# A change to a kernel

A Trainium2 kernel in raw Bass. Each change is traced through the code before it is run; then its result is given, and at the end why.

## The inputs

From the reference program:

~~~python
kernel_name = 'mk_gps_d1_gnn_r16_3d0857'
~~~

The reference program's inputs, by name, type and shape:

~~~text
x: float32 [3125, 256]
src: int32 [100000]
dst: int32 [100000]
edge_attr_3: float32 [100000, 3]
L0_gnn_W1: float32 [256, 259]
L0_gnn_b1: float32 [256]
L0_gnn_W2: float32 [256, 512]
L0_mix_Wq: float32 [4, 256, 256]
L0_mix_Wk: float32 [4, 256, 256]
L0_mix_Wv: float32 [4, 256, 256]
L0_mix_Wo: float32 [4, 256, 256]
L0_mix_bo: float32 [4, 256]
L0_mix_ln1_g: float32 [4, 256]
L0_mix_ln1_b: float32 [4, 256]
L0_mix_W1: float32 [4, 256, 1024]
L0_mix_b1: float32 [4, 1024]
L0_mix_W2: float32 [4, 1024, 256]
L0_mix_b2: float32 [4, 256]
L0_mix_ln2_g: float32 [4, 256]
L0_mix_ln2_b: float32 [4, 256]
L0_ffn_gate_w: float32 [256, 16]
L0_ffn_gate_b: float32 [16]
L0_ffn_w1: float32 [16, 256, 512]
L0_ffn_b1: float32 [16, 512]
L0_ffn_w2: float32 [16, 512, 256]
L0_ffn_b2: float32 [16, 256]
L0_ffn_gamma: float32 [256]
L0_ffn_beta: float32 [256]
~~~

## The kernel

This version passes the check below. Parts that the changes do not touch are left out, as marked.

~~~python
import concourse.bass as bass
from concourse import mybir
from contextlib import ExitStack
INPUTS = ['x', 'src', 'dst', 'edge_attr_3', 'L0_gnn_W1', 'L0_gnn_b1', 'L0_gnn_W2',
          'L0_mix_Wq', 'L0_mix_Wk', 'L0_mix_Wv', 'L0_mix_Wo', 'L0_mix_bo', 'L0_mix_ln1_g', 'L0_mix_ln1_b',
          'L0_mix_W1', 'L0_mix_b1', 'L0_mix_W2', 'L0_mix_b2', 'L0_mix_ln2_g', 'L0_mix_ln2_b',
          'L0_ffn_gate_w', 'L0_ffn_gate_b', 'L0_ffn_w1', 'L0_ffn_b1', 'L0_ffn_w2', 'L0_ffn_b2',
          'L0_ffn_gamma', 'L0_ffn_beta']
def build(nc, x, src, dst, edge_attr, gnn_W1, gnn_b1, gnn_W2,
          Wq, Wk, Wv, Wo, bo, ln1_g, ln1_b, W1, b1, W2, b2, ln2_g, ln2_b,
          gate_w, gate_b, ew1, eb1, ew2, eb2, gamma, beta, out):
    f32, f32r, bf16, i32 = mybir.dt.float32, mybir.dt.float32r, mybir.dt.bfloat16, mybir.dt.int32
    ALU, ACT, AX = mybir.AluOpType, mybir.ActivationFunctionType, mybir.AxisListType
    ds = bass.ds
    N, D = x.shape
    T = 125
    NT = N // T
    GT = 5
    NG = NT // GT
    KD = D // 128
    L = Wq.shape[0]
    H, DH = 8, D // 8
    FF = W1.shape[2]
    NF = FF // 128
# ... lines 25 to 32 left out
    NS = E // SE
    EP = 100
    EC = NS // EP
    NPAIR = NS + NT - 1
    PG = 2
    NEG = NPAIR // PG
    PQ = NPAIR // EC
    AC = EC * ST
    ROUNDS = -(-NS * NT // NPAIR)
    EA = 3
    NE, F = ew1.shape[0], ew1.shape[2]
    NFE = F // 128
    SL = 128
    SPLIT = ((0, 112), (112, T))
    MT = (2 * N + NE * (SL - 1)) // SL
# ... lines 48 to 57 left out
    with ExitStack() as ctx:
        def sb(name, shape, dt=f32):
            return ctx.enter_context(nc.sbuf_tensor(name, shape, dt))
# ... lines 61 to 65 left out
        def sem(name):
            return ctx.enter_context(nc.semaphore(name))
        X = sb("X", [T, NT * D])
        agg = sb("agg", [T, NT * D])
        ident = sb("ident", [128, 128])
# ... lines 71 to 89 left out
        inv_tile = over("inv_tile", [T, 2, NT, 2 * MT], bf16)
        PAD = PC[0][1] * T
        TTW = GT * T + 1
        TT = sb("TT", [128, KD, TTW])
        xT_all = over("xT", [128, 2, KD, 128], f32)
        xT_room = sb("xT_room", [128, 2 * KD * 128])
        QT = sb("QT", [128, KD, GT * T])
        V5 = sb("V5", [T, GT, KD, 129])
# ... lines 98 to 104 stand in the diff
        mvA = sb("mvA", [T, NT, 2])
        stdA = sb("stdA", [T, NT])
# ... lines 107 to 148 left out
        rounds_i = sb("rounds_i", [1, 1], i32)
        bank = [pb(f"bank{i}", [128, 512]) for i in range(8)]
        edge_bank, sum_bank = (bank[1], bank[2]), bank[3]
        RING = [bank[4], bank[6], bank[7]]
        ROW = [bank[5], bank[0]]
        SC = hid[:, :, :].rearrange("p f n -> p (f n)")
# ... lines 155 to 193 left out
        tok_p = sb("tok_p", [T, 1])
        tok_t = sb("tok_t", [T, NT])
# ... lines 196 to 205 left out
        iota_e = sb("iota_e", [T, NE])
# ... lines 207 to 213 left out
        NTE, GTE = NT * NE, GT * NE
        sel12 = router[:, 0:2 * NTE]
# ... lines 216 to 229 stand in the diff
        XB = 4
        W1e = [W1_s[:, :, F * i:F * i + F] for i in range(2)] + [
# ... lines 232 to 238 stand in the diff
        hT = [QT[:, i, 0:NFE * SL].rearrange("p (c n) -> p c n", n=SL) for i in range(2)]
        yo = [sb("yo0", [128, D])[:, :], eT[:, 1, D:2 * D]]
# ... lines 241 to 247 left out
        chosen = agg[:, 0:NT * MT].bitcast(bf16).rearrange("p (k t m) -> p k t m", k=2, m=MT)
# ... lines 249 to 252 left out
        consts, cdep, wparts_done, ws_done, wT_T, wT_cp = (sem(n) for n in ("consts", "cdep", "wparts_done", "ws_done", "wT_T", "wT_cp"))
# ... lines 254 to 273 left out
        b_stat, b_aggr, b_std, b_rstd = (sem(n) for n in ("b_stat", "b_aggr", "b_std", "b_rstd"))
        l_init, k_max, m_new, nb_done, cd_done, m_cp, corr_done = (sem(n) for n in (
            "l_init", "k_max", "m_new", "nb_done", "cd_done", "m_cp", "corr_done"))
        cn_done, rk_done = sem("cn_done"), sem("rk_done")
        q_max, q_exp, q_sum, q_rec, q_norm = (sem(n) for n in ("q_max", "q_exp", "q_sum", "q_rec", "q_norm"))
        edges_done, x_added, zn_made = sem("edges_done"), sem("x_added"), sem("zn_made")
        c_ss, c_nrm, c_rn, c_y, c_stat, c_aggr, c_std, c_rstd = (sem(n) for n in (
# ... lines 281 to 286 stand in the diff
        y_out, row_made, w_made, w_slots, y_sum = (sem(n) for n in ("y_out", "row_made", "w_made", "w_slots", "y_sum"))
        sum_out = [sem(f"sum_out{i}") for i in range(2)]
        rows_back = [sem(f"rows_back{g}") for g in range(NG)]
        f_n, out_done = sem("f_n"), sem("out_done")
# ... lines 291 to 296 left out
        LNU = 2 * KD
        RING_GA = 4 + LNU + GT
        RP = ((0, 2), (2, 3), (3, 5))
        NRP = len(RP)
# ... lines 301 to 308 left out
        RING_E, ROW_E = RING_C + 3 * NRP * NG, ROW_C + (NRP + 1) * NG
        ring_x = [RING_C + 2 * NRP * g + NRP * max(g - 2, 0) for g in range(NG)]
        ring_agg = [u + NRP for u in ring_x]
        ring_z = [ring_agg[g + 2] + NRP if g + 2 < NG else RING_E - NRP * (NG - g) for g in range(NG)]
        row_out = [ROW_C + NRP * g + max(g - 1, 0) for g in range(NG)]
        row_gate = [row_out[g + 2] - 1 if g + 2 < NG else ROW_E - (NG - g) for g in range(NG)]
# ... lines 315 to 324 stand in the diff
            return ring_k(l, NG) + RING_MP + sum(RING_GP[:g])
        def row_k(l, g):
            return ROW_A + l * ROW_L + g * ROW_GA
# ... lines 328 to 334 stand in the diff
            return 3 + NG + sum(1 + (n + 2 < NG) for n in range(g))
# ... lines 336 to 364 left out
        def pe_edges(ge, group, s, first=False):
# ... lines 366 to 392 left out
        def dve_edges(e, ge, group, s, first=False, last=False):
# ... lines 394 to 425 left out
        def sp_attr(ge, e, s, first=False):
# ... lines 427 to 467 left out
        def pool_tables_a(r):
# ... lines 469 to 477 left out
        def pe_tables(r):
# ... lines 479 to 487 left out
        def act_tables(r):
            nc.scalar.wait_ge(t_T, r * 3 + 1)
            nc.scalar.activation(blk_row[0:1, :], bank[6][0:1, 0:NPAIR], ACT.Copy).then_inc(t_cp, 1)
            for n, (b, to) in enumerate(((1, src_T), (3, dst_T))):
                nc.scalar.wait_ge(t_T, r * 3 + 2 + n)
                for c in range(EC):
                    nc.scalar.activation(to[:, ST * PQ * c:ST * PQ * (c + 1)].rearrange("p (q i) -> p i q", i=ST),
                                         bank[b + c][0:ET, 0:ST * PQ].rearrange("p (i q) -> p i q", i=ST), ACT.Copy).then_inc(t_cp, 1)
        def sp_tables(r):
            by_tile = attr_d.rearrange("(c q) i r e -> c i q (r e)", q=PQ)
            for c in range(AC):
                nc.sync.wait_ge(a_split, r * (4 * AC) + 4 * c + 4)
                for i in range(3):
                    nc.sync.dma_start(by_tile[c // ST, c % ST][:, 9 * i * ET:9 * (i + 1) * ET],
# ... lines 502 to 510 stand in the diff
                    first(r)
                    if middle is not None:
                        with eng.Fori(1, NEG - 1) as e:
                            middle(e, r * NEG + e)
                    last(r)
        block = ctx.enter_context(nc.Block())
        @block.sync
        def _(sp):
# ... lines 519 to 552 left out
            def load(dst_ap, src_ap, s):
                sp.dma_start(dst_ap, src_ap).then_inc(s, 16)
            def attr_group(group, e):
                for s in range(PG):
                    sp_attr(group * PG + s, e * PG + s, s)
# ... lines 558 to 583 left out
            for a, b in SPLIT:
                sp.dma_start(y_d[1][0:N, :].rearrange("(t p) d -> p t d", p=T)[a:b],
                             zeros[a:b, :].unsqueeze(1).to_broadcast([b - a, NT, D])).then_inc(y_out, 16)
# ... lines 587 to 592 stand in the diff
            attr_steps(EG_FIRST * PG + PG, EG_FIRST * PG + PG + ST_A)
            for l in range(L):
                attr_steps(step_k(l, 0) + (PG if l == 0 else 0), step_k(l, NG) + 1)
# ... lines 596 to 598 left out
                else:
                    sp.wait_ge(cn_done, L + 1)
# ... lines 601 to 603 left out
                attr_steps(step_k(l, NG) + 1, step_k(l + 1, 0))
                if l + 1 < L:
                    sp.wait_ge(row_full, row_k(l + 1, 0))
# ... lines 607 to 616 stand in the diff
            sp.wait_ge(ring_full, ring_x[0] + NRP)
            load_rows(XN_B[2], xn_d, 2, rows_back[2])
            sp.wait_ge(edges_done, 1)
            load_rows(X_B[3], x, 3, x_in[3])
            for i in range(2):
                sp.dma_start(y_d[i][N:N + SL, :], gam_s[:, :]).then_inc(y_out, 16)
            sp.wait_ge(ring_full, ring_x[1] + NRP)
# ... lines 624 to 629 stand in the diff
                    sp.dma_start(zn_d[g * GT * T:(g + 1) * GT * T, :].rearrange("(t p) d -> p t d", p=T)[a:b],
                                 agg[a:b, g * GT * D:(g + 1) * GT * D].rearrange("p (t d) -> p t d", d=D)).then_inc(zn_out, 16)
                for a, b in SPLIT:
                    sp.dma_start(y_d[0][g * GT * T:(g + 1) * GT * T, :].rearrange("(t p) d -> p t d", p=T)[a:b],
# ... lines 634 to 655 stand in the diff
                for i in range(2):
# ... lines 657 to 664 left out
        def _(pool):
# ... lines 666 to 682 left out
            pool.affine_select(out=hm, in_=hm, compare_op=ALU.is_ge, fill=0.0, base=DH - 1,
                               pattern=[[DH, 128 // DH], [0, DH]], channel_multiplier=-1).then_inc(consts, 1)
            pool.iota(iota_n[:, :], [[1, T]], base=0, channel_multiplier=0, allow_small_or_imprecise_dtypes=True).then_inc(consts, 1)
            pool.iota(iota_s[:, :], [[1, SL]], base=0, channel_multiplier=0, allow_small_or_imprecise_dtypes=True).then_inc(consts, 1)
            pool.iota(spare_row[:, :], [[0, 1]], base=N, channel_multiplier=1, allow_small_or_imprecise_dtypes=True).then_inc(consts, 1)
            pool.iota(tok_p[:, :], [[0, 1]], base=-T, channel_multiplier=1, allow_small_or_imprecise_dtypes=True).then_inc(consts, 1)
            pool.iota(tok_t[:, :], [[1, NT]], base=1, channel_multiplier=0, allow_small_or_imprecise_dtypes=True).then_inc(consts, 1)
# ... lines 690 to 696 stand in the diff
            pool.memset(arest[:, 3:5, :], 0.0).then_inc(zmade, 1)
            pool.memset(agg[:, :], 0.0).then_inc(consts, 1)
# ... lines 699 to 715 left out
            def gathers(e):
                for j in range(PG * ST):
                    if j % 2 == 0:
                        pool.wait_ge(z_done, e * (2 * PG) + j // 2 + 1)
# ... lines 720 to 738 stand in the diff
                if m >= XB:
                    pool.wait_ge(ring_full, RING_E + 1 + max(2 * (m - XB) - 1, 0))
                pool.indirect_dma_start(xs[m % XB], None, zn_d[:, :],
                                        bass.IndirectOffsetOnAxis(ap=slot_tok[:, m:m + 1], axis=0)).then_inc(xs_in[m % XB], 16)
# ... lines 743 to 752 left out
            for m in range(MT):
                if m + XB < MT:
                    slot_rows(m + XB)
                if m % 8 == 4 and m // 8 < NG:
                    part = tile(X, m // 8 * GT, GT).rearrange("p (t d) -> p t d", d=D)
                    pool.tensor_tensor(part, part, bet_s[0:T, :].unsqueeze(1).to_broadcast([T, GT, D]), ALU.add).then_inc(xb_done, 1)
                add_rows(m)
        @block.scalar
# ... lines 761 to 768 stand in the diff
                act.wait_ge(wT_T, 2 + i)
                act.activation(W2T[:, 2 * i:2 * i + 2, :].rearrange("p k d -> p (k d)"), bank[7 if i == 0 else 5][:, :], ACT.Copy).then_inc(wT_cp, 1)
            def std(to, var, s):
                act.activation(to, var, ACT.Sqrt, bias=epsc[0:T, :]).then_inc(s, 1)
            def features(u, loc, gain, shift):
                for pc, (a, b) in enumerate(PC):
                    for k in range(KD):
                        i = KD * pc + k
                        act.wait_ge(ring_full, u + i + 1)
                        act.activation(TT[:, k, TT_PIECES[pc]], RING[(loc + i) % 3][:, 0:(b - a) * T], ACT.Identity,
                                       bias=shift(k), scale=gain(k)).then_inc(ring_act, 1)
# ... lines 780 to 786 stand in the diff
                for j in range(GT):
                    act.wait_ge(hn_done, g * GT + j + 1)
                    act.activation(tile(X, g * GT + j), hn[:, j, :], ACT.Copy).then_inc(xcopied, 1)
                    copy_tile(g * GT + j, j, TT[:, :, j * T:(j + 1) * T], T)
            act.wait_ge(ws_done, 49)
            act.activation(Wst[:, :], bank[5][:, :].bitcast(bf16), ACT.Copy).then_inc(wT_cp, 1)
            act_tables(0)
            act.wait_ge(par_in, (4 * L + L) * 16)
            def edges(group, s):
                act_edges(group * PG + s, s)
            def both(group):
                for s in range(PG):
# ... lines 799 to 804 stand in the diff
                def ln_col(l, w, k):
# ... lines 806 to 829 left out
                for g in range(NG):
                    u0, q0 = ring_k(l, g), l * (2 * NG) + g * 2
                    for pc, (a, b) in enumerate(PC):
                        act.wait_ge(cd_done, q0 + pc + 1)
                        act.activation(corr[:, pc, :], cdiff[:, pc, :], ACT.Exp).then_inc(corr_done, 1)
# ... lines 835 to 841 stand in the diff
                    for j in range(GT):
# ... lines 843 to 859 left out
                for g in range(NG):
                    u0, e0 = ring_p(l, g), step_p(l, g)
                    for f in range(NF):
                        for pc, (a, b) in enumerate(PC):
                            u = u0 + 2 * f + pc
                            act.wait_ge(ring_full, u + 1)
                            act.activation(hid[:, f, a * T:b * T], RING[(u - RING_A) % 3][:, 0:(b - a) * T], ACT.Gelu,
                                           bias=b1_s[:, l * NF + f:l * NF + f + 1]).then_inc(ring_act, 1)
# ... lines 868 to 890 left out
            def pairs_T(u, to):
                for i, (a, b) in enumerate(RP):
                    act.wait_ge(ring_full, u + i + 1)
# ... lines 894 to 902 stand in the diff
                    for j in range(a, b):
                        act.activation(sqj[:, j, :], HLB[g % 2][:, j, :], ACT.Square, accum_out=ss[:, j:j + 1]).then_inc(c_ss, 1)
                act.wait_ge(c_ss, g * GT + GT)
                act.activation(nrm[:, :], ss[:, :], ACT.Sqrt).then_inc(c_nrm, 1)
            pairs_T(ring_agg[0], TT)
# ... lines 908 to 936 stand in the diff
                for t in range(XB):
                    expert_tile(i * XB + (1 + t), (1 + t) % XB)
            for m in range(MT - XB + 1, MT):
# ... lines 940 to 943 left out
        @block.tensor
# ... lines 945 to 951 stand in the diff
                    ins = pe.transpose(bank[6][:, 256 * k + 128 * h:256 * k + 128 * h + 128], gW1[:, h, 128 * k:128 * k + 128], ident[:, :])
# ... lines 953 to 971 left out
            def tile_T(u, loc, rows, parts=T):
                to = slot(u, loc)
# ... lines 974 to 976 left out
            def row(u, loc, products, cols=D, parts=T):
                to = row_slot(u, loc)
# ... lines 979 to 981 left out
            def rows(u, loc, i, products):
                a, b = RP[i]
                to = row_slot(u + i, loc + i)
# ... lines 985 to 1006 left out
            def edges(group, s, first=False):
                pe_edges(group * PG + s, group, s, first=first)
            def both(group, first=False):
                for s in range(PG):
                    edges(group, s, first=first and s == 0)
# ... lines 1012 to 1017 stand in the diff
                pe.wait_ge(ring_act, u - 1)
                return RING[(u - RING_A) % 3]
# ... lines 1020 to 1022 left out
            def rows_at(u, i, products, inner=None):
                a, b = RP[i]
                to = row_of(u + i)
# ... lines 1026 to 1032 left out
            def normalised_T(n, u):
                for pc, (a, b) in enumerate(PC):
                    for k in range(KD):
                        to = ring(u + KD * pc + k)
# ... lines 1037 to 1042 left out
            for l in range(L):
# ... lines 1044 to 1047 left out
                def queries_T(g):
                    pe.wait_ge(q_norm, l * NG + g + 1)
                    for j in range(GT):
                        to = ring(ring_qT(l, g) + j)
# ... lines 1052 to 1065 left out
                for g in range(NG):
                    u0, r0 = ring_k(l, g), row_k(l, g)
                    pe.wait_ge(ring_act, u0 + 1)
                    for pc, (a, b) in enumerate(PC):
                        for h in range(KD):
                            to = ring(u0 + 2 * pc + h)
                            for k in range(KD):
                                ins = pe.matmul(to[:, 0:(b - a) * T], Wk_s[:, k, 128 * h:128 * h + 128], TT[:, k, TT_PIECES[pc]],
                                                start=k == 0, stop=k == KD - 1)
# ... lines 1075 to 1081 stand in the diff
                    for pc, (a, b) in enumerate(PC):
                        for j in range(a, b):
                            pe.wait_ge(ring_act, u0 + (2 * pc + 3))
                            to = ring(u0 + LNU + 4 + j)
# ... lines 1086 to 1089 left out
                    for pc, (a, b) in enumerate(PC):
                        to = row_of(r0 + NRP + pc)
# ... lines 1092 to 1104 left out
                to = ring(uM)
# ... lines 1106 to 1121 left out
                for g in range(NG):
                    u0, e0, r2 = ring_p(l, g), step_p(l, g), row_f2(l, g)
                    for f in range(NF):
                        part = slice(128 * f, 128 * f + 128)
                        for pc, (a, b) in enumerate(PC):
                            if f == 0:
                                pe.wait_ge(ring_act, ring_h2(l, g) + (KD * pc + KD + 1))
                            to = ring(u0 + 2 * f + pc)
# ... lines 1130 to 1158 left out
            def pairs_T(u, rows):
                for i, (a, b) in enumerate(RP):
                    to = ring(u + i)
                    for k in range(KD):
                        for j in range(a, b):
                            at = (k * (b - a) + j - a) * T
                            ins = pe.transpose(to[:, at:at + T], rows(j)[:, 128 * k:128 * k + 128], ident[0:T, 0:T])
                    ins.then_inc(ring_full, 1)
            def graph_T(g):
# ... lines 1168 to 1175 stand in the diff
                pe.wait_ge(t_cp, r * 5 + 5)
                pe.sem_inc(settle_pe, 1)
                both(r * NEG, first=True)
# ... lines 1179 to 1185 stand in the diff
                pairs_T(ring_agg[g], lambda j: tile(agg, g * GT + j))
            def graph_rows(g):
                for i in range(NRP):
                    pe.wait_ge(ring_act, ring_agg[g] + i + 2)
                    rows_at(row_out[g], i, lambda j: [(QT[:, k, j * T:(j + 1) * T], W2T[:, k, :]) for k in range(KD)]
                            + [(TT[:, k, j * T:(j + 1) * T], W2T[:, KD + k, :]) for k in range(KD)])
            def gate(g):
                pe.wait_ge(zn_made, g * GT + GT)
                pairs_T(ring_z[g], lambda j: tile(agg, g * GT + j))
                to = row_of(row_gate[g])
                for j in range(GT):
                    pe.wait_ge(ring_act, ring_z[g] + pair_of(j) + 2)
                    for k in range(KD):
                        ins = pe.matmul(to[0:T, j * NE:(j + 1) * NE], eT[:, k, j * T:(j + 1) * T], gw_s[:, k, :], start=k == 0, stop=k == KD - 1)
                ins.then_inc(row_full, 1)
            def ranks(g):
                pe.wait_ge(r_mask, g + 1)
                part = slice(g * GTE, (g + 1) * GTE)
                pe.matmul(bank[1][0:T, part], tri[:, :], mask[:, part], start=True, stop=False)
                pe.matmul(bank[1][0:T, part], ones[0:T, 0:T], counted[:, part], start=False, stop=True)
            for g in range(NG):
                if g:
                    graph_T(g)
                sums_T(g)
                if g >= 2:
# ... lines 1211 to 1223 stand in the diff
                    ins = pe.matmul(RING[2][:, 0:2 * MT], inv_row[:, k, t, :], inv_tile[:, k, t, :], start=k == 0 and t == 0,
                                    stop=k == 1 and t == NT - 1)
                ins.then_inc(inv_done, 1)
            def slots_T(mi, s):
                pe.wait_ge(xs_in[s], mi * 16 + 16)
                for k in range(KD):
# ... lines 1230 to 1236 stand in the diff
                                        start=k == 0, stop=k == KD - 1)
                ins.then_inc(ring_full, 1)
            def down(m, mi, s):
                pe.wait_ge(w2_in[s], mi * 32 + 32)
# ... lines 1241 to 1244 left out
            def expert_tile(m, mi, s, first=False, last=False):
                u = m * 2 + (RING_E + 1)
                pe.wait_ge(ring_act, u + 1 if first else u)
                if not last:
                    slots_T(mi + (s + 1) // XB, (s + 1) % XB)
                up(mi, s)
                if not first:
                    pe.wait_ge(ring_act, u + 1)
                    down(m - 1, mi - (s == 0), (s - 1) % XB)
# ... lines 1254 to 1271 left out
        def _(dve):
# ... lines 1273 to 1278 left out
            chain = [0]
            def link(ins):
# ... lines 1281 to 1287 stand in the diff
            link(dve.tensor_reduce(hl[:, EC:2 * EC], dt, AX.X, ALU.min))
            link(dve.tensor_tensor(above, hl[:, :].unsqueeze(2).to_broadcast([EP, 2 * EC, NT - 1]),
                                   thr[:, :].unsqueeze(1).to_broadcast([EP, 2 * EC, NT - 1]), ALU.is_ge))
# ... lines 1291 to 1362 left out
            def edges(e, group, s, first=False, last=False):
                dve_edges(e * PG + s, group * PG + s, group, s, first=first, last=last)
            def both(e, group, first=False, last=False):
                for s in range(PG):
                    edges(e, group, s, first=first and s == 0, last=last and s == PG - 1)
# ... lines 1368 to 1371 left out
            for e in range(EG_FIRST):
                both(e, e, first=e == 0)
# ... lines 1374 to 1381 stand in the diff
                dve.wait_ge(a_std, n)
# ... lines 1383 to 1385 left out
            for l in range(L):
# ... lines 1387 to 1442 left out
                for g in range(NG):
# ... lines 1444 to 1446 left out
                    for pc, (a, b) in enumerate(PC):
# ... lines 1448 to 1458 left out
                        dve.scalar_tensor_tensor(cdiff[:, pc, :], mO[:, :], SCALE, nb[:, pc, :], ALU.mult, ALU.add).then_inc(cd_done, 1)
                        dve.wait_ge(cd_done, q0 + pc + 1)
                        dve.tensor_copy(mO[:, :], mN[:, :]).then_inc(m_cp, 1)
                        for i in ((0, 1), (2,))[pc]:
                            c, d = RP[i]
# ... lines 1464 to 1470 stand in the diff
                    if g == 0 and l > 0:
                        inverse_std(NG - 2, NG, l * A_STD + 1)
                    step(eg + 1)
                    for pc in range(2):
# ... lines 1475 to 1477 left out
                        for h in range(KD):
                            ins = dve.scalar_tensor_tensor(ctxS[:, h, :], ctxS[:, h, :], corr[:, pc, h:h + 1],
# ... lines 1480 to 1505 left out
                for g in range(NG):
# ... lines 1507 to 1538 left out
                    if l + 1 < L:
                        row_stats(g, r2, 1, st5, a_stat)
# ... lines 1541 to 1548 stand in the diff
                dve_acc(r * NPAIR + (NPAIR - 1), block_of(NPAIR - 1))
            def tables(r):
# ... lines 1551 to 1557 stand in the diff
            steps = [0]
            def then(ins):
                steps[0] += 1
                ins.then_inc(r_step, 1)
                dve.wait_ge(r_step, steps[0])
# ... lines 1563 to 1594 left out
            def top_two(g):
# ... lines 1596 to 1611 left out
                for t in range(g * GT, (g + 1) * GT):
                    add = dve.tensor_tensor(counted[:, (t + 1) * NE:(t + 2) * NE], counted[:, t * NE:(t + 1) * NE],
# ... lines 1614 to 1631 left out
            then(dve.tensor_scalar(te_i[:, :], bank[1][0:T, NTE:NTE + NE], float(SL - 1), None, ALU.add))
# ... lines 1633 to 1638 stand in the diff
                                   ste[:, :].unsqueeze(1).to_broadcast([T, NT, NE]), ALU.add))
            then(dve.tensor_tensor(chosen_at.rearrange("p (k n) -> p k n", k=2), sel12.rearrange("p (k n) -> p k n", k=2),
                                   slotp.unsqueeze(1).to_broadcast([T, 2, NTE]), ALU.mult))
            then(dve.tensor_reduce(posf[:, :], chosen_at.rearrange("p (k e) -> p k e", e=NE), AX.X, ALU.add))
            dve.tensor_copy(pos[:, :], posf[:, :]).then_inc(r_pos, 1)
            dve.wait_ge(r_pos, 1)
            dve.tensor_scalar(at_i[:, :], pos[:, :], 7, None, ALU.logical_shift_right)
            then(dve.tensor_scalar(row_i[:, :], pos[:, :], SL - 1, None, ALU.bitwise_and))
# ... lines 1647 to 1652 stand in the diff
                              at_b[:, :].unsqueeze(2).to_broadcast([T, 2 * NT, MT]), ALU.is_equal).then_inc(r_split, 1)
# ... lines 1654 to 1668 stand in the diff
            dve.tensor_scalar(slot_t[:, :], slot_t[:, :], 0.0, spare_row[:, :], ALU.is_equal, ALU.mult).then_inc(row_made, 1)
            dve.wait_ge(r_exp, 1)
# ... lines 1671 to 1731 left out
~~~

## The check

Each version is built for the chip and then run in the instruction-level simulator with its race detector on. The run must end, and the outputs must be finite and agree with the reference within bounds. A version can fail by a data race, a semaphore race, a deadlock, NaN or inf, wrong values, a read of memory that it has not written, or a refusal by the build. The simulator fills memory that was never written with NaN and refuses most reads of bytes that still belong to an earlier tile.

## Change 1, to the kernel above

~~~diff
--- before.py
+++ after.py
@@ -98,7 +98,6 @@
         eT = sb("eT", [128, KD, GT * T])
         hid = sb("hid", [128, NF, GT * T])
         M_s = sb("M_s", [128, KD, D])
-        b1_all = sb("b1_all", [128, NE * NFE])
         st5 = sb("st5", [T, GT, 6])
         mv5 = sb("mv5", [T, GT, 2])
         std5 = sb("std5", [T, GT])
@@ -216,14 +215,18 @@
         mask, counted = router[:, 2 * NTE:3 * NTE], router[:, 3 * NTE:4 * NTE + NE]
         lg2, rtmp = (router[:, 4 * NTE + NE + GTE * i:4 * NTE + NE + GTE * (i + 1)] for i in range(2))
         chosen_at, slotp = SC[0:T, 0:2 * NTE], SC[0:T, 2 * NTE:3 * NTE]
-        jt = sb("jt", [T, MT])
-        ejc = SC[0:1, 3 * GT * D:3 * GT * D + MT * NE].rearrange("p (m e) -> p m e", e=NE)
         te = sb("te", [T, NE])
         ce = sb("ce", [T, NE])
         ste = sb("ste", [T, NE])
         onee = sb("onee", [T, NT])
-        ejf = sb("ejf", [1, MT])
-        ej_row = sb("ej_row", [1, MT], i32)
+        ejf = sb("ejf", [MT, 1])
+        ej_col = sb("ej_col", [MT, 1], i32)
+        ce_off = sb("ce_off", [MT, NE])
+        ej_hot = sb("ej_hot", [MT, NE])
+        ej_junk = sb("ej_junk", [MT, NE])
+        hotT = sb("hotT", [NE, MT])
+        eb1_s = SC[0:NE, 3 * GT * D:3 * GT * D + F]
+        b1_t = sb("b1_t", [128, NFE, MT])
         te_i, te_s = (sb(n, [T, NE], i32) for n in ("te_i", "te_s"))
         posf = sb("posf", [T, 2 * NT])
         pos = sb("pos", [T, 2 * NT], i32)
@@ -232,7 +235,6 @@
             SC[:, KD * F * i:KD * F * (i + 1)].rearrange("p (k f) -> p k f", f=F) for i in range(2)]
         W2e = [W2_s[:, NFE * i:NFE * i + NFE, :] for i in range(2)] + [
             SC[:, 2 * KD * F + NFE * D * i:2 * KD * F + NFE * D * (i + 1)].rearrange("p (c d) -> p c d", d=D) for i in range(2)]
-        b1e = [sb(f"b1e{i}", [128, NFE]) for i in range(XB)]
         b2e = [brow[:, D * i:D * i + D] for i in range(XB)]
         xs = [sb(f"xs{i}", [128, D])[:, :] for i in range(2)] + [TT[:, i, 0:D] for i in range(2)]
         xT = [xT_all[:, i, :, :] for i in range(2)]
@@ -281,6 +283,7 @@
             "c_ss", "c_nrm", "c_rn", "c_y", "c_stat", "c_aggr", "c_std", "c_rstd"))
         r_step, r_e21, r_exp, r_rank, r_pos, r_split, r_half = (sem(n) for n in (
             "r_step", "r_e21", "r_exp", "r_rank", "r_pos", "r_split", "r_half"))
+        r_hot = sem("r_hot")
         xb_done, ej_done, inv_done, inv_cp = sem("xb_done"), sem("ej_done"), sem("inv_done"), sem("inv_cp")
         b1_in, eb_out = sem("b1_in"), sem("eb_out")
         xs_in, w1_in, w2_in = ([sem(f"{n}_in{i}") for i in range(XB)] for n in ("xs", "w1", "w2"))
@@ -315,10 +318,10 @@
         HN_L = 3 * NT
         EG_FIRST = 2
         ST_A, ST_M = 2, 4
-        ST_K = [2, 2, 3, 2, 2]
+        ST_K = [[2, 3 - l % 2, 3, 2, 2] for l in range(L)]
         ST_P = [8, 8, 8, 8, 7]
-        ST_L = sum(ST_K) + ST_M + sum(ST_P)
-        EG_LAST = (EG_FIRST * PG + ST_A + L * ST_L) // PG
+        ST_B = [EG_FIRST * PG + ST_A + sum(sum(n) + ST_M + sum(ST_P) for n in ST_K[:l]) for l in range(L + 1)]
+        assert ST_B[L] == NPAIR
         def ring_k(l, g):
             return RING_A + l * RING_L + LNU + g * RING_GA
         def ring_p(l, g):
@@ -328,7 +331,7 @@
         def row_p(l, g):
             return row_k(l, NG) + ROW_MP + sum(ROW_GP[:g])
         def step_k(l, g):
-            return EG_FIRST * PG + ST_A + l * ST_L + sum(ST_K[:g])
+            return ST_B[l] + (sum(ST_K[l][:g]) if l < L else 0)
         def step_p(l, g):
             return step_k(l, NG) + ST_M + sum(ST_P[:g])
         def set_p(g):
@@ -502,9 +505,10 @@
                                       ATS[c % AB].rearrange("p r e -> p (r e)")).then_inc(a_out[c % AB], 16)
             for i in range(AB):
                 nc.sync.wait_ge(a_out[i], r * (len(range(i, AC, AB)) * 48) + len(range(i, AC, AB)) * 48)
-        def more_rounds(eng, tables, first, middle, last):
+        def round_count(eng):
             eng.wait_ge(rounds_done, 1)
-            rounds = eng.value_load(rounds_i[0:1, 0:1], min_val=1, max_val=ROUNDS)
+            return eng.value_load(rounds_i[0:1, 0:1], min_val=1, max_val=ROUNDS)
+        def more_rounds(eng, rounds, tables, first, middle, last):
             with eng.If(rounds > 1):
                 with eng.Fori(1, rounds) as r:
                     tables(r)
@@ -587,6 +591,7 @@
             def attr_steps(a, b):
                 for ge in range(a, b):
                     sp_attr(ge, ge, ge % PG)
+            rounds = round_count(sp)
             def load_rows(to, rows, g, done):
                 for a, b in SPLIT:
                     sp.dma_start(to[a:b, :, :], rows[g * GT * T:(g + 1) * GT * T, :].rearrange("(t p) d -> p t d", p=T)[a:b]).then_inc(done, 16)
@@ -607,10 +612,9 @@
                     weights_B(l + 1)
             sp.wait_ge(ring_full, ring_p(L - 1, NG - 1) + 2 * NF)
             load_rows(X_B[1], x, 1, x_in[1])
-            attr_steps(step_k(L, 0), NPAIR)
             sp.wait_ge(row_full, ROW_C)
             load_rows(XN_B[1], xn_d, 1, rows_back[1])
-            more_rounds(sp, sp_tables, lambda r: attr_group(r * NEG, 0), lambda e, ge: attr_group(ge, e),
+            more_rounds(sp, rounds, sp_tables, lambda r: attr_group(r * NEG, 0), lambda e, ge: attr_group(ge, e),
                         lambda r: attr_group(r * NEG + (NEG - 1), NEG - 1))
             load_rows(X_B[2], x, 2, x_in[2])
             load_rows(X_B[4], x, 4, x_in[4])
@@ -624,6 +628,8 @@
             load_rows(XN_B[3], xn_d, 3, rows_back[3])
             sp.wait_ge(ring_full, ring_x[2] + NRP)
             load_rows(XN_B[4], xn_d, 4, rows_back[4])
+            sp.wait_ge(edges_done, 1)
+            sp.dma_start(eb1_s, eb1).then_inc(b1_in, 16)
             def keep_rows(g):
                 sp.wait_ge(zn_made, g * GT + GT)
                 for a, b in SPLIT:
@@ -634,22 +640,20 @@
                                  agg[a:b, g * GT * D:(g + 1) * GT * D].rearrange("p (t d) -> p t d", d=D)).then_inc(y_out, 16)
             for g in range(NG):
                 keep_rows(g)
-            def expert_tile(m, s, first=False):
-                ex = sp.value_load(ej_row[0:1, ds(m, 1)], min_val=0, max_val=NE - 1)
-                if not first:
+            def expert_tile(m):
+                s = m % XB
+                ex = sp.value_load(ej_col[m:m + 1, 0:1], min_val=0, max_val=NE - 1)
+                if m >= XB:
                     sp.wait_ge(row_dve, m + (ROW_E + 2 - XB))
                 load(W1e[s], ew1[ds(ex, 1)].rearrange("o (k p) f -> p (o k) f", p=128), w1_in[s])
-                load(b1e[s][:, :], b1_all[:, ds(ex * NFE, NFE)], w1_in[s])
                 load(W2e[s].rearrange("p (h j) d -> p h (j d)", j=2), ew2[ds(ex, 1)].rearrange("o (h p j) d -> p (o h) (j d)", p=128, j=2), w2_in[s])
                 load(b2e[s][0:3, :], erow_d[ds(ex, 1)].rearrange("o r d -> (o r) d"), w2_in[s])
-            sp.wait_ge(b1_in, 16)
             sp.wait_ge(eb_out, 16)
             sp.wait_ge(ej_done, 1)
-            for s in range(XB):
-                expert_tile(s, s, first=True)
-            with sp.Fori(1, MT // XB) as i:
-                for s in range(XB):
-                    expert_tile(i * XB + s, s)
+            for m in range(MT):
+                if m == 2:
+                    sp.wait_ge(r_pos, 1)
+                expert_tile(m)
             for i in range(2):
                 sp.wait_ge(sum_out[i], MT // 2 * 16)
             for g in range(NG):
@@ -690,7 +694,6 @@
             pool.iota(iota_e[:, :], [[1, NE]], base=-NE, channel_multiplier=0, allow_small_or_imprecise_dtypes=True).then_inc(consts, 1)
             pool.iota(thr[:, :], [[T, NT - 1]], base=T, channel_multiplier=0, allow_small_or_imprecise_dtypes=True).then_inc(consts, 1)
             pool.iota(thr2[:, :], [[NPAIR, ROUNDS]], base=0, channel_multiplier=0, allow_small_or_imprecise_dtypes=True).then_inc(consts, 1)
-            pool.iota(jt[:, :], [[1, MT]], base=0, channel_multiplier=0, allow_small_or_imprecise_dtypes=True).then_inc(consts, 1)
             pool.iota(pid[:, :], [[PQ, EC]], base=0, channel_multiplier=1, allow_small_or_imprecise_dtypes=True).then_inc(consts, 1)
             pool.memset(brow[:, :], 0.0).then_inc(brow_z, 1)
             pool.memset(arest[:, 0:3, :], 1.0).then_inc(zmade, 1)
@@ -720,19 +723,16 @@
                     at = e * PG * ST + j
                     pool.indirect_dma_start(G[:, j, :], None, P_d[:, :],
                                             bass.IndirectOffsetOnAxis(ap=src_T[:, at:at + 1], axis=0)).then_inc(g_in[j], 16)
+            rounds = round_count(pool)
             for e in range(NEG):
                 gathers(e)
             pool.sem_inc(st_ready, NEG)
-            more_rounds(pool, pool_tables_a, pool_edges, None, lambda r: None)
+            more_rounds(pool, rounds, pool_tables_a, pool_edges, None, lambda r: None)
             for g in range(NG):
                 part = tile(X, g * GT, GT).rearrange("p (j d) -> p j d", d=D)
                 pool.wait_ge(x_in[g], 64)
                 pool.wait_ge(row_dve, row_f2(L - 1, g) + NRP + 1)
                 pool.tensor_tensor(part, part, X_B[g][:, :, :], ALU.add).then_inc(x_added, 1)
-            pool.wait_ge(r_split, 3)
-            for k in range(2):
-                pool.tensor_tensor(inv_tile[:, k, :, MT:2 * MT], chosen[:, k, :, :],
-                                   tok_t[:, :].unsqueeze(2).to_broadcast([T, NT, MT]), ALU.mult).then_inc(r_half, 1)
             pool.wait_ge(inv_done, 3)
             pool.wait_ge(late_in, 64)
             def slot_rows(m):
@@ -761,8 +761,6 @@
         def _(act):
             act.sem_inc(ring_act, 1)
             act.sem_inc(xcopied, GT)
-            with nc.allow_non_contiguous_dma(reason="short vectors to columns"):
-                act.dma_start(b1_all[:, :].rearrange("p (h j) -> p h j", j=2), eb1.rearrange("e (h p j) -> p (e h) j", p=128, j=2)).then_inc(b1_in, 16)
             act.wait_ge(wT_T, 1)
             act.activation(W1T[:, :, :].rearrange("p k d -> p (k d)"), bank[6][:, :], ACT.Copy).then_inc(wT_cp, 1)
             for i in range(2):
@@ -780,7 +778,7 @@
             def copy_tile(u, loc, to, w, parts=128):
                 act.wait_ge(ring_full, u + 1)
                 act.activation(to, RING[loc % 3][0:parts, 0:256].rearrange("p (k n) -> p k n", k=KD)[:, :, 0:w], ACT.Copy).then_inc(ring_act, 1)
-            act.wait_ge(consts, 19)
+            act.wait_ge(consts, 18)
             act.wait_ge(p_mv, NG)
             std(stdA[:, :], mvA[:, :, 1], pstd)
             for g in range(NG):
@@ -799,6 +797,7 @@
                     edges(group, s)
             for e in range(EG_FIRST):
                 both(e)
+            rounds = round_count(act)
             def step(ge):
                 act_edges(ge, ge % PG)
             for l in range(L):
@@ -835,7 +834,7 @@
                         for h in range(KD):
                             act.activation(eT[:, h, a * T:b * T], RING[(u0 + 2 * pc + h - RING_A) % 3][:, 0:(b - a) * T], ACT.Exp,
                                            bias=nb[:, pc, h:h + 1], scale=SCALE).then_inc(ring_act, 1)
-                        if pc == 0 and ST_K[g] == 3:
+                        if pc == 0 and ST_K[l][g] == 3:
                             step(step_k(l, g))
                     first_norm(u0 + 4, u0 + 4 - RING_A)
                     step(step_k(l, g + 1) - 2)
@@ -894,9 +893,7 @@
                     act.activation(to[:, :, a * T:b * T], RING[(u + i - RING_A) % 3][:, 0:KD * (b - a) * T].rearrange("p (k n) -> p k n", k=KD),
                                    ACT.Copy).then_inc(ring_act, 1)
             pairs_T(ring_x[0], QT)
-            for e in range(EG_LAST, NEG):
-                both(e)
-            more_rounds(act, act_tables, lambda r: both(r * NEG), lambda e, ge: both(ge), lambda r: both(r * NEG + (NEG - 1)))
+            more_rounds(act, rounds, act_tables, lambda r: both(r * NEG), lambda e, ge: both(ge), lambda r: both(r * NEG + (NEG - 1)))
             def lengths(g):
                 for i, (a, b) in enumerate(RP):
                     act.wait_ge(row_dve, row_out[g] + i + 2)
@@ -908,29 +905,41 @@
             for g in range(NG):
                 if g + 1 < NG:
                     pairs_T(ring_x[g + 1], QT)
+                    pairs_T(ring_agg[g + 1], TT)
+                if 1 <= g < NG - 1:
+                    pairs_T(ring_z[g - 1], eT)
                 lengths(g)
-                if g + 1 < NG:
-                    pairs_T(ring_agg[g + 1], TT)
-                if g >= 1:
+                if g == NG - 1:
                     pairs_T(ring_z[g - 1], eT)
                 act.wait_ge(c_aggr, g * GT + GT)
                 std(std5[:, :], mv5[:, :, 1], c_std)
             pairs_T(ring_z[NG - 1], eT)
             act.wait_ge(r_e21, 1)
             act.activation(e21[:, :], e21[:, :], ACT.Exp).then_inc(r_exp, 1)
+            act.wait_ge(r_split, 3)
+            act.activation(inv_tile[:, :, :, 0:MT].rearrange("p k t m -> p (k t) m"), chosen[:, :, :, :].rearrange("p k t m -> p (k t) m"),
+                           ACT.Copy, scale=tok_p[:, :]).then_inc(r_half, 1)
+            for t in range(NT):
+                ins = act.activation(inv_tile[:, 1, t, MT:2 * MT], chosen[:, 1, t, :], ACT.Copy, scale=float(t + 1))
+            ins.then_inc(r_half, 1)
+            act.wait_ge(r_hot, 1)
+            act.activation(hotT[:, :], bank[2][0:NE, 0:MT], ACT.Copy).then_inc(r_hot, 1)
+            act.wait_ge(r_hot, 3)
+            act.activation(b1_t[:, :, :].rearrange("p c m -> p (c m)"), bank[2][:, 128:128 + NFE * MT], ACT.Copy).then_inc(r_hot, 1)
+            act.wait_ge(r_hot, 4)
             def slots_T(u, s):
                 act.wait_ge(ring_full, u + 1)
                 act.activation(xT[s][:, :, :], RING[0][:, 0:KD * SL].rearrange("p (k n) -> p k n", k=KD), ACT.Copy).then_inc(ring_act, 1)
-            def hidden(u, s):
+            def hidden(u, s, m):
                 act.wait_ge(ring_full, u + 1)
                 for c in range(NFE):
-                    ins = act.activation(hT[s % 2][:, c, :], RING[1 + s % 2][:, c * SL:(c + 1) * SL], ACT.Relu, bias=b1e[s][:, c:c + 1])
+                    ins = act.activation(hT[s % 2][:, c, :], RING[1 + s % 2][:, c * SL:(c + 1) * SL], ACT.Relu, bias=b1_t[:, c, m:m + 1])
                 ins.then_inc(ring_act, 1)
             def expert_tile(m, s, last=False):
                 u = m * 2 + (RING_E + 1)
                 if not last:
                     slots_T(u, (s + 1) % 2)
-                hidden(u + (0 if last else 1), s)
+                hidden(u + (0 if last else 1), s, m)
             slots_T(RING_E, 0)
             expert_tile(0, 0)
             for i in range(MT // XB - 1):
@@ -945,7 +954,7 @@
         def _(pe):
             pe.sem_inc(s_done, 2)
             pe.sem_inc(cn_done, 1)
-            pe.wait_ge(consts, 19)
+            pe.wait_ge(consts, 18)
             pe.wait_ge(gw_in, 48)
             for k in range(KD):
                 for h in range(KD):
@@ -1012,6 +1021,7 @@
             for e in range(EG_FIRST):
                 both(e, first=e == 0)
             pe.wait_ge(brow_out, 16 + L * 16)
+            rounds = round_count(pe)
             def step(ge):
                 pe_edges(ge, ge // PG, ge % PG)
             def ring(u):
@@ -1075,7 +1085,7 @@
                             ins.then_inc(ring_full, 1)
                         for i in ((0, 1), (2,))[pc]:
                             rows_at(r0, i, lambda j: [(TT[:, k, tt_cols(j)], Wv_s[:, k, :]) for k in range(KD)])
-                        if pc == 0 and ST_K[g] == 3:
+                        if pc == 0 and ST_K[l][g] == 3:
                             step(step_k(l, g))
                     normalised_T(l * SETS + g + 1, u0 + 4)
                     step(step_k(l, g + 1) - 2)
@@ -1168,8 +1178,6 @@
                 pe.wait_ge(rows_back[g], 32)
                 pairs_T(ring_x[g], lambda j: XN_B[g][:, j, :])
             graph_T(0)
-            for e in range(EG_LAST, NEG):
-                both(e)
             pe_sums(NPAIR - 1, 1)
             pe.wait_ge(ring_act, ring_agg[0] + 1)
             def pe_first(r):
@@ -1179,7 +1187,7 @@
             def pe_last(r):
                 both(r * NEG + (NEG - 1))
                 pe_sums(r * NPAIR + (NPAIR - 1), 1)
-            more_rounds(pe, pe_tables, pe_first, lambda e, ge: both(ge), pe_last)
+            more_rounds(pe, rounds, pe_tables, pe_first, lambda e, ge: both(ge), pe_last)
             pe.wait_ge(late_in, 64)
             pe.wait_ge(edges_done, 1)
             def sums_T(g):
@@ -1211,13 +1219,20 @@
                     gate(g - 2)
                 graph_rows(g)
             gate(NG - 2)
-            for g in range(NG - 2):
+            gate(NG - 1)
+            for g in range(NG):
                 ranks(g)
-            gate(NG - 1)
-            ranks(NG - 2)
-            ranks(NG - 1)
             pe.matmul(bank[1][0:T, NTE:NTE + NE], ones[0:T, 0:T], counted[:, NTE:NTE + NE], start=True, stop=True).then_inc(r_rank, 1)
             for k in range(2):
+                if k == 0:
+                    pe.wait_ge(ej_done, 2)
+                    pe.transpose(bank[2][0:NE, 0:MT], ej_hot[:, :], ident[0:MT, 0:MT]).then_inc(r_hot, 1)
+                    pe.wait_ge(r_hot, 2)
+                    pe.wait_ge(b1_in, 16)
+                    for c in range(NFE):
+                        ins = pe.matmul(bank[2][:, 128 + c * MT:128 + (c + 1) * MT], eb1_s[:, c // 2 * 256 + c % 2:c // 2 * 256 + 256:2], hotT[:, :],
+                                        start=True, stop=True)
+                    ins.then_inc(r_hot, 1)
                 pe.wait_ge(inv_cp, k + 2)
                 pe.wait_ge(r_half, k + 1)
                 for t in range(NT):
@@ -1230,7 +1245,7 @@
                     ins = pe.transpose(RING[0][:, SL * k:SL * (k + 1)], xs[s][:, 128 * k:128 * k + 128], ident[:, :])
                 ins.then_inc(ring_full, 1)
             def up(mi, s):
-                pe.wait_ge(w1_in[s], mi * 32 + 32)
+                pe.wait_ge(w1_in[s], mi * 16 + 16)
                 for c in range(NFE):
                     for k in range(KD):
                         ins = pe.matmul(RING[1 + s % 2][:, c * SL:(c + 1) * SL], W1e[s][:, k, c // 2 * 256 + c % 2:c // 2 * 256 + 256:2], xT[s % 2][:, k, :],
@@ -1281,7 +1296,7 @@
                 chain[0] += 1
                 ins.then_inc(base_step, 1)
                 dve.wait_ge(base_step, chain[0])
-            dve.wait_ge(consts, 19)
+            dve.wait_ge(consts, 18)
             dve.wait_ge(dst_in, 16)
             dt = dst_tiles.rearrange("p (c e) -> p c e", e=SE)
             dve.tensor_reduce(hl[:, 0:EC], dt, AX.X, ALU.max)
@@ -1374,8 +1389,9 @@
             for i in range(AB):
                 dve.wait_ge(a_out[i], len(range(i, AC, AB)) * 48)
             dve.wait_ge(xn_out, 32)
+            rounds = round_count(dve)
             def step(ge):
-                edges(ge // PG, ge // PG, ge % PG)
+                edges(ge // PG, ge // PG, ge % PG, last=ge == NPAIR - 1)
             heads = lambda ap: ap.rearrange("p (h d) -> p h d", d=DH)
             all_heads = qe[:, :, :].rearrange("p j (h d) -> p (j h) d", d=DH)
             def inverse_std(a, b, n):
@@ -1464,7 +1480,7 @@
                             dve.wait_ge(row_full, r0 + i + 1)
                             dve.tensor_copy(V5[:, c:d, :, 0:128].rearrange("p j k n -> p (j k) n"),
                                             ROW[(r0 + i - ROW_A) % 2][0:T, 0:(d - c) * D].rearrange("p (k n) -> p k n", n=128)).then_inc(row_dve, 1)
-                        if pc == 0 and ST_K[g] == 3:
+                        if pc == 0 and ST_K[l][g] == 3:
                             step(eg)
                     eg = step_k(l, g + 1) - 2
                     step(eg)
@@ -1541,8 +1557,6 @@
                         row_stats(g, r2, 2, st5, a_stat)
                         aggregate(a_stat, a_aggr, l * NT + g * GT + NT, st5, mv5)
                         keep_stats(g, l * NT + g * GT + NT, a_aggr, a_mv)
-            for e in range(EG_LAST, NEG):
-                both(e, e, last=e == NEG - 1)
             dve_acc(NPAIR - 1, block_of(NPAIR - 1))
             def dve_last(r):
                 both(NEG - 1, r * NEG + (NEG - 1), last=True)
@@ -1551,7 +1565,7 @@
                 dve_tables_a(r)
                 dve_tables_b(r)
                 dve.wait_ge(t_cp, r * 5 + 5)
-            more_rounds(dve, tables, lambda r: both(0, r * NEG, first=True), lambda e, ge: both(e, ge), dve_last)
+            more_rounds(dve, rounds, tables, lambda r: both(0, r * NEG, first=True), lambda e, ge: both(e, ge), dve_last)
             dve.memset(counted[:, 0:NE], 0.0).then_inc(edges_done, 1)
             dve.wait_ge(late_in, 64)
             dve.wait_ge(edges_done, 1)
@@ -1633,6 +1647,10 @@
             then(dve.tensor_scalar(te_s[:, :], te_i[:, :], 7, None, ALU.logical_shift_right))
             then(dve.tensor_copy(te[:, :], te_s[:, :]))
             then(dve.tensor_tensor_scan(ce[:, :], onee[:, 0:NE], te[:, :], 0.0, ALU.mult, ALU.add))
+            then(dve.tensor_scalar(ce_off[:, :], ce[0:MT, :], float(-T), None, ALU.add))
+            then(dve.tensor_scalar(ej_junk[:, :], ce_off[:, :], tok_p[0:MT, :], None, ALU.is_le, ALU.add, accum_out=ejf[:, :]))
+            then(dve.tensor_scalar(ejf[:, :], ejf[:, :], float(NE - 1), None, ALU.min))
+            dve.tensor_copy(ej_col[:, :], ejf[:, :]).then_inc(ej_done, 1)
             then(dve.tensor_tensor(ste[:, :], ce[:, :], te[:, :], ALU.subtract))
             then(dve.tensor_scalar(ste[:, :], ste[:, :], float(SL), None, ALU.mult))
             then(dve.tensor_tensor(slotp.rearrange("p (t e) -> p t e", e=NE), bank[1][0:T, 0:NTE].rearrange("p (t e) -> p t e", e=NE),
@@ -1647,6 +1665,8 @@
             dve.tensor_copy(at_b[:, :], at_i[:, :]).then_inc(r_split, 1)
             dve.tensor_copy(row_b[:, :], row_i[:, :]).then_inc(r_split, 1)
             dve.wait_ge(r_split, 2)
+            then(dve.tensor_scalar(ejf[:, :], ejf[:, :], float(-NE), None, ALU.add))
+            dve.tensor_scalar(ej_hot[:, :], iota_e[0:MT, :], ejf[:, :], None, ALU.is_equal).then_inc(ej_done, 1)
             dve.wait_ge(zn_out, NG * 32)
             dve.wait_ge(y_out, NG * 32 + 64)
             dve.tensor_tensor(chosen[:, :, :, :].rearrange("p k t m -> p (k t) m"), iota_s[:, 0:MT].unsqueeze(1).to_broadcast([T, 2 * NT, MT]),
@@ -1654,15 +1674,11 @@
             def slot_rows(k):
                 dve.tensor_tensor(inv_row[:, k, :, :], iota_s[:, :].unsqueeze(1).to_broadcast([T, NT, SL]),
                                   row_b[:, k * NT:(k + 1) * NT].unsqueeze(2).to_broadcast([T, NT, SL]), ALU.is_equal).then_inc(inv_cp, 1)
+            dve.wait_ge(r_split, 3)
+            dve.tensor_tensor(inv_tile[:, 0, :, MT:2 * MT], chosen[:, 0, :, :], tok_t[:, :].unsqueeze(2).to_broadcast([T, NT, MT]),
+                              ALU.mult).then_inc(inv_cp, 1)
             slot_rows(0)
-            dve.wait_ge(r_split, 3)
-            dve.tensor_scalar(inv_tile[:, :, :, 0:MT].rearrange("p k t m -> p (k t) m"), chosen[:, :, :, :].rearrange("p k t m -> p (k t) m"),
-                              tok_p[:, :], None, ALU.mult).then_inc(inv_cp, 1)
             slot_rows(1)
-            then(dve.tensor_tensor(ejc, ce[0:1, :].unsqueeze(1).to_broadcast([1, MT, NE]),
-                                   jt[0:1, :].unsqueeze(2).to_broadcast([1, MT, NE]), ALU.is_le))
-            then(dve.tensor_reduce(ejf[:, :], ejc, AX.X, ALU.add))
-            dve.tensor_scalar(ej_row[:, :], ejf[:, :], float(NE - 1), None, ALU.min).then_inc(ej_done, 1)
             dve.wait_ge(inv_done, 2)
             then(dve.tensor_copy(slot_t[:, :], RING[2][:, MT:2 * MT]))
             dve.scalar_tensor_tensor(slot_tok[:, :], slot_t[:, :], float(T), RING[2][:, 0:MT], ALU.mult, ALU.add).then_inc(inv_done, 1)
~~~

### Trace

1. Hunks in order.
- Allocations: `b1_all`, `jt`, `ejc`, `ej_row` and `b1e` go. `ejf`, `ej_col`, `ce_off`, `ej_hot` and `ej_junk` (MT partitions), `hotT`, `eb1_s` (inside `SC`) and `b1_t` come. Semaphore `r_hot` is new.
- Steps: `ST_K` becomes per layer, `ST_B` replaces `ST_L`, and `EG_LAST` goes with its tail loops.
- `round_count` splits off the `rounds_i` read and moves it earlier on five engines.
- SP: a new `eb1` load with `b1_in`, the `b1_in` wait removed, the expert loop unrolled, and a `r_pos` wait at m=2.
- Pool: the `jt` iota and the `inv_tile` products leave.
- ACT: the `b1_all` DMA leaves, the graph tail is reordered, and `inv_tile`, `hotT` and `b1_t` work is added.
- PE: gate/ranks order changes, a transpose and matmuls go into `bank[2]`, and the `w1_in` count changes.
- DVE: the tile-expert computation moves early, and `inv_cp` order changes.

2. Counts of `consts`. One incrementing iota goes (`jt`), and the waits in ACT, PE and DVE go 19 to 18. This closes.

3. Step counts. NT = 25 (five groups of `GT = 5`). `NPAIR = NS + NT - 1`, with NS = 100·EC, gives 224 for EC = 2. `ST_B[0]` = 4+2 = 6. Even layers hold 12+4+39 = 55 and odd ones 54. With L = 4 the sum is 6+218 = 224, so `assert ST_B[L] == NPAIR` can hold. The old total was 6+216 = 222, and its tail group 111 held the missing two. The extra step at g=1 of even layers is taken in ACT, PE and DVE by `ST_K[l][g] == 3`. SP's range runs to `step_k(l + 1, 0)`, which reaches 224. DVE passes `last=ge == NPAIR - 1`. The line that sets `eg` before DVE's extra step is left out.

4. `round_count` placed earlier: can an engine wait for a value that needs that engine later? `rounds_done` is raised in left-out lines, so this stays undecided. Nothing printed shows a cycle.

5. Tile-expert values. `tok_p` holds p−125 and `ce_off` holds ce−125, so `is_le` counts the experts with ce ≤ p, on partition p = m. This equals the old row form. `ce` is the same on every partition, since its source is a product with `ones`. The `min` keeps it at most NE−1. Later `ejf − NE` is compared with `iota_e` = e−NE, which gives a one-hot row. Each dependent read follows a `then` wait. The in-place change of `ejf` follows the `ej_col` copy and several waited instructions on the same engine. The values are right.

6. `r_hot` chain. PE transpose → 1; ACT copy to `hotT` → 2; PE matmuls → 3; ACT copy to `b1_t` → 4; ACT then waits for 4. Each value has one producer and no cycle. In `bank[2]`, columns 0..MT and 128.. hold the two results. With NFE = 4 and MT at most 56, 128+224 = 352 fits 512 columns. The Skill's PSUM page raises an error for two engines on one bank and quadrant together; here the semaphores alternate them. This closes.

7. `inv_tile` halves. DVE writes the k=0 upper half (`inv_cp` 1), then `slot_rows(0)` (2), then `slot_rows(1)` (3). ACT writes both lower halves (`r_half` 1) and the k=1 upper half (2). PE waits for `k + 2` and `k + 1`: k=0 gets lower halves, DVE's half and row 0; k=1 gets the rest. Closed.

8. Graph tail order. ACT's trip g now takes x[g+1], agg[g+1], z[g−1], then `lengths(g)`. PE's trip g+1 is `graph_T`, `sums_T`, `gate(g-1)`, `graph_rows`. Ring order agrees. `gate(g-1)` needs the rows that DVE writes after ACT's trip g−1, already issued. No cycle is visible.

9. `w1_in`: one load of 16 per tile is left, and `up` waits for `mi * 16 + 16`. Closed. Whether MT separate `value_load` calls fit the registers is not shown.

10. Is `eb1_s` free of other users between its load and its read? It is `SC[0:NE, 3 * GT * D:3 * GT * D + F]`. KD = 2 and D = 256, so the start is 3·5·256 = 3840. `SC` is also the home of `W1e[2:4]` and `W2e[2:4]`, with `W2e[3]` at `2 * KD * F + NFE * D` for `NFE * D` columns.

11. The value of F. `c * SL` inside a 512-column bank limits NFE to 4, and the 256-blocks of `c // 2 * 256` make F 256 or 512. The old `ejc` at 3840 requires `SC` (NF·625 columns) to pass 3840, so NF is at least 7. An FF of 1024 or so in `W1_s` would hold four weights if F were 256, yet only two are put in `W1_s` and two in `SC`. F = 512 and NFE = 4 follow as the fitting sizes. Then `W2e[2]` is columns 2048..3072, `W2e[3]` is 3072..4096, and `eb1_s` is 3840..4352. Columns 3840..4096 on partitions 0..NE−1 are shared.

12. In the earlier code that address was safe: `ejc` was finished before `ej_done`, and SP loaded weights only after `ej_done`.

13. The new order. SP runs `sp.dma_start(eb1_s, eb1).then_inc(b1_in, 16)`, then keep_rows, then waits for `eb_out` and `ej_done` 1, loads m=0 and m=1, waits for `r_pos` 1, and loads m=2 and m=3. For m=3, `m >= XB` is false, so no further wait stands before `load(W2e[s]...)`. `r_pos` protects `chosen_at` and `slotp` (columns from 0), whose last read precedes it. It says nothing of `eb1_s`.

14. The reader. PE's matmul on `eb1_s` waits for `r_hot` 2. That needs ACT's `hotT` copy, which stands behind `act.wait_ge(r_split, 3)` and the `inv_tile` activations. DVE raises `r_split` 3 only after `r_pos`, the shifts, the one-hot and the `chosen` comparison. So the read comes well after `r_pos`, while SP is free to issue `W2e[3]` right after `r_pos`. No semaphore from that matmul reaches SP before m=3.

15. Also the two writes: SP's wait on `b1_in` is removed, and only PE waits for it. The Trainium skill's DMA page says that two DMAs through one engine or queue are not ordered in their writes; completion semaphores are. So `eb1` and `W2e[3]` have no direct printed ordering either.

16. Weighing. The overlap of `W2e[3]` with PE's read of `eb1_s` is unordered, and in likely timing the weights land first and give wrong biases. The race detector would report the unordered access before any comparison. The remaining doubt is F, inferred from the placement, plus the unseen register and `rounds_done` lines. The forecast is a data race on `SC` columns 3840..4096.

Verdict before the run: it fails with a data race (chance of passing: 12 in 100).

### Result

The version failed with a data race.

~~~text
RaceCondition: Single-core race (core 0)
WRITE(hid) without proper synchronization with prior op WRITE(hid) that updates b1_in to 16, but this WRITE only waited on b1_in >= 0. Both are SDMA packets (numbered per (queue, engine) ring, over the whole run, in the order their producers registered them): prior is packets on HWDGE queue of SP (qSPDynamicHW) engines 0,1,2,3,4,5,6,7,8,9,10,11,12,13,14,15 (#403 on engine 0); current is packets on HWDGE queue of SP (qSPDynamicHW) engines 0,1,2,3,4,5,6,7,8,9,10,11,12,13,14,15 (#434 on engine 0): the two DMAs spray these bytes over their engines differently (or the simulator does not know which  [cut]
Prior Instruction I-947 :  SP DMACopy wait:S[edges_done]>=1 out=[dt.float32@hid_set+3840:[[5000, 16], [1, 512]]] in=[dt.float32@in_L0_ffn_b1_set:[[512, 16], [1, 512]]] queue=qSPDynamicHW mode=Copy oob_is_err=True cce_op=AluOpType.bypass single_packet=False ant_dge_precooked=True  update:S[b1_in]+=16
Current Instruction I-1050 :  SP DMACopy out=[dt.float32@hid_set+3072:[[5000, 128], [512, 2], [1, 512]], R64[SP_bcreg0_lo:SP_bcreg0_hi]] in=[dt.float32@in_L0_ffn_w2_set:R[SP_tmp_1047][[512, 128], [65536, 2], [1, 512]], R64[SP_bcreg0_lo:SP_bcreg0_hi]] queue=qSPDynamicHW mode=Copy oob_is_err=True cce_op=AluOpType.bypass single_packet=False ant_dge_precooked=True  update:S[w2_in3]+=16
~~~

## Trying a fix

Steps 13 to 15 found it: I-947 is the `eb1_s` load at `hid` column 3840, signalling `b1_in`; I-1050 is the `W2e[3]` load from 3072 for tile 3. SP must wait until PE's matmuls, themselves behind `b1_in`, raise `r_hot` to 3.

~~~diff
--- before.py
+++ after.py
@@ -654,4 +654,6 @@
                 if m == 2:
                     sp.wait_ge(r_pos, 1)
+                if m == 3:
+                    sp.wait_ge(r_hot, 3)
                 expert_tile(m)
             for i in range(2):
~~~

`r_hot` 3 follows PE's wait on `b1_in` and its reads of `eb1_s`, so both conflicts with `W2e[3]` close. ACT's later increment to 4 follows count 3 and is safe. The chain needs `keep_rows` and the `eb1` load, both issued earlier by SP, and nothing of tile 3, so no deadlock is expected. The left-out uses of `SC` and the many unrolled loads remain the main risk of a second fault. Chance of passing: 85 in 100.

The patched version passed the check.

The run confirms that `sp.wait_ge(r_hot, 3)` removes the reported race and brings in no deadlock; the patched version was not run on a chip. It cures the fault: PE's wait on `b1_in` and its reads now precede `W2e[3]`. It gives up the overlap of tile 3's loads with that chain, `W1e[3]` included, though that ends at column 2047; the wait could stand before `load(W2e[s]...)`.

## Why change 1 failed

The rule that decides the case is from the Trainium skill's DMA page: a later DMA, even on the same queue, does not wait for an earlier one's write; the completion semaphore orders them. Before the change, `ejc` was finished before `ej_done`, which SP awaited. A chip could be harmed: the weights could overwrite the biases before PE reads them (not run).

The trace in hindsight. The forecast was right. Steps 10, 11 and 13 decided it, and step 15 named the reported pair; step 16 ranked PE's read of `eb1_s` first, which the message does not name. Step 6 is false: "MT at most 56, 128+224 = 352". With N = 3125 and NE = 16, MT = (6250 + 2032) // 128 = 64, and the columns reach 128 + 256 = 384, still within 512. Step 8 is false for the last trip: `if g == NG - 1` puts `pairs_T(ring_z[g - 1], eT)` after `lengths(g)`, which agrees with PE's `gate(NG - 2)` after the last `graph_rows`. Step 11's F = 512 was inferred from sizes; the message's shapes confirm it. Steps 4 and 9 rested on left-out lines: `rounds_done` and the count of `value_load` registers. The patched version keeps both and passes, so neither fails in the simulator.

To carry over. When a change places a DMA-filled buffer whose last reader is an engine instruction in space that a later write reuses, compute both ranges of partitions and columns and, where they overlap, require a wait or an explicit drain that covers the first DMA's completion, and its last reader, before the later write is issued.
